# A change to a kernel

A Trainium2 kernel in raw Bass. Each change is traced through the code before it is run; then its result is given, and at the end why.

## The inputs

From the reference program:

~~~python
kernel_name = 'mk_macaron_d1_jaxref_r4_55c593'
_drawn_inputs = setup_inputs
def setup_inputs(seed: int=0):
    np.random.seed(seed)
    _w = jnp.asarray
    def _L0_attn_setup():
        import jax, jax.numpy as jnp
        import numpy as np
        B, L, D = (4, 512, 512)
        E, N, DT, DC = (1024, 16, 128, 4)
        EPS = 1e-05
        key = jax.random.key(seed)
        ks = jax.random.split(key, 12)
        s = lambda k, shape, scale: jax.random.normal(k, shape, jnp.float32) * scale
        return {'x': jax.random.normal(ks[0], (B, L, D), jnp.float32), 'norm_w': jnp.ones((D,), jnp.float32), 'W_skip': s(ks[1], (E, D), 0.02), 'W_in': s(ks[2], (E, D), 0.02), 'conv_w': s(ks[3], (E, 1, DC), 0.1), 'conv_b': jnp.zeros((E,), jnp.float32), 'Wd1': s(ks[4], (DT, E), 0.02), 'Wd2': s(ks[5], (E, DT), 0.02), 'bd2': jnp.zeros((E,), jnp.float32), 'WB': s(ks[6], (N, E), 0.02), 'WC': s(ks[7], (N, E), 0.02), 'A_log': s(ks[8], (E, N), 0.5), 'W_D': jnp.ones((E,), jnp.float32), 'W_out': s(ks[9], (D, E), 0.02)}
    _L0_attn_in = _L0_attn_setup()
    def _L0_ffn_setup():
        import jax, jax.numpy as jnp
        import numpy as np
        def _sparsify_2to4(h):
            B, S, I = h.shape
            g = h.reshape(B, S, I // 4, 4)
            a = jnp.abs(g)
            _, idx = jax.lax.top_k(a, 2)
            pos = jnp.arange(4)
            mask = (pos == idx[..., 0:1]) | (pos == idx[..., 1:2])
            return (g * mask.astype(g.dtype)).reshape(B, S, I)
        key = jax.random.key(seed)
        k1, k2, k3, k4 = jax.random.split(key, 4)
        B, S, H, I = (4, 512, 512, 2048)
        x = jax.random.normal(k1, (B, S, H), dtype=jnp.float32)
        w_gate = jax.random.normal(k2, (H, I), dtype=jnp.float32) / np.sqrt(H)
        w_up = jax.random.normal(k3, (H, I), dtype=jnp.float32) / np.sqrt(H)
        w_down = jax.random.normal(k4, (I, H), dtype=jnp.float32) / np.sqrt(I)
        return {'x': x, 'w_gate': w_gate, 'w_up': w_up, 'w_down': w_down}
    _L0_ffn_in = _L0_ffn_setup()
    _d = {'L0_attn_x': _L0_attn_in['x'], 'L0_attn_norm_w': _L0_attn_in['norm_w'], 'L0_attn_W_skip': _L0_attn_in['W_skip'], 'L0_attn_W_in': _L0_attn_in['W_in'], 'L0_attn_conv_w': _L0_attn_in['conv_w'], 'L0_attn_conv_b': _L0_attn_in['conv_b'], 'L0_attn_Wd1': _L0_attn_in['Wd1'], 'L0_attn_Wd2': _L0_attn_in['Wd2'], 'L0_attn_bd2': _L0_attn_in['bd2'], 'L0_attn_WB': _L0_attn_in['WB'], 'L0_attn_WC': _L0_attn_in['WC'], 'L0_attn_A_log': _L0_attn_in['A_log'], 'L0_attn_W_D': _L0_attn_in['W_D'], 'L0_attn_W_out': _L0_attn_in['W_out'], 'L0_ffn_w_gate': _L0_ffn_in['w_gate'], 'L0_ffn_w_up': _L0_ffn_in['w_up'], 'L0_ffn_w_down': _L0_ffn_in['w_down']}
    _x0 = _d['L0_attn_x']
    _d['L0_attn_x'] = jax.random.normal(jax.random.fold_in(jax.random.key(seed), 1), (8, 512, 512), dtype=_x0.dtype)
    del _x0
    return _d
def setup_inputs(seed=0):
    import zlib
    import numpy as np
    out = dict(_drawn_inputs(seed))
    spreads = {'L0_attn_norm_w': (1.0, 0.2),
     'L0_attn_conv_b': (0.0, 0.1),
     'L0_attn_bd2': (0.0, 0.1),
     'L0_attn_W_D': (1.0, 0.2)}
    factors = {}
    for name, (base, spread) in spreads.items():
        noise = np.random.default_rng([zlib.crc32(name.encode()), seed]).standard_normal(out[name].shape)
        drawn = base * np.exp(spread * noise) if base else spread * noise
        out[name] = jnp.asarray(drawn.astype(out[name].dtype))
    for name, factor in factors.items():
        out[name] = (out[name] * factor).astype(out[name].dtype)
    return out
~~~

## The kernel

This version passes the check below. Parts that the changes do not touch are left out, as marked.

~~~python
import numpy as np
import concourse.bass as bass
from concourse import mybir
from contextlib import ExitStack
B, L, D = 8, 512, 512
E, N, DT, DC = 1024, 16, 128, 4
I = 2048
P = 128
KD = D // P
KE = E // P
QUADS = I // (4 * P)
UNITS = N * KE
# ... lines 13 to 17 left out
EPS = 1e-05
C_NORM = 0
C_CW = C_NORM + KD
C_CB = C_CW + KE * DC
C_BD = C_CB + KE
C_AL = C_BD + KE
C_WD = C_AL + KE * N
SMALL = C_WD + KE
BANK_DT, BANK_BC = 0, 1
BANK_OUT = [(t + 2) % 4 for t in range(KD)]
# ... lines 28 to 36 stand in the diff
LOAD_H = 6 * STEP + 2
PROJECT = 5 * STEP + 6
class Walk:
    def __init__(self):
        self.n = {}
        self.reg = None
        self.start = None
        self.per = {}
    def count(self, name):
        return self.n.get(name, 0)
    def add(self, name, k=1):
        self.n[name] = self.count(name) + k
    def enter(self, reg, per):
        self.reg, self.per, self.start = reg, per, dict(self.n)
    def leave(self, reps):
        for name, v in self.n.items():
            d = v - self.start.get(name, 0)
            assert d == self.per.get(name, d), (name, d)
            self.n[name] = v + (reps - 1) * d
        self.reg = None
    def at(self, name, value=None):
        value = self.count(name) if value is None else value
        if self.reg is None or not self.per.get(name):
            return max(value, 0)
        return self.reg * self.per[name] + value
class Body:
    def __init__(self, b, ffn1, ffn2, scan, project, norm_next, reg=None, steps=8):
        self.b, self.reg = b, reg
        self.kinds = ([("G" if ffn1 else None)] * 4 + [("F" if ffn2 else None)] * 4)[8 - steps:]
        self.scan, self.project, self.norm_next = scan, project, norm_next
# ... lines 67 to 70 left out
        self.side = []
        self.at_tick = []
        for tick in range(self.ticks):
            s, q = divmod(tick, STEP)
            new = []
            if ffn2 and steps == 8 and tick in (NORM_F, NORM_F + 2):
                new.append(("mean" if tick == NORM_F else "var", "F"))
            if project and tick in (NORM_M, NORM_M + 2):
                new.append(("mean" if tick == NORM_M else "var", "M"))
            if q >= 4 and s > 0 and self.kinds[s - 1]:
                new.append(("down", s - 1, q - 4))
            if project and 0 <= tick - PROJECT < 2 * KE:
# ... lines 83 to 85 left out
            self.side += new
        passes = [(3 * KD if self.kinds[tick // STEP] else 2 * KD) + 4 * KD * len(self.at_tick[tick]) for tick in range(self.ticks)]
        self.lead = LEAD if scan else 0
        ends = [self.lead + (UNITS - LEAD) * sum(passes[:tick + 1]) // sum(passes) if scan else 0 for tick in range(self.ticks)]
        self.units_at = [range(a, b) for a, b in zip([self.lead] + ends, ends)]
        if norm_next:
            self.side += [("mean", "G"), ("var", "G")]
        if self.kinds[-1]:
            self.side += [("down", steps - 1, t) for t in range(KD)]
    def index(self, key):
        return self.side.index(key)
# ... lines 97 to 100 left out
def per_body():
    full = Body(1, True, True, True, True, True)
    per = {"product_ready": full.units + KD + START_JOBS, "side_ready": len(full.side)}
    banks = [BANK_DT, BANK_BC] + BANK_OUT + BANK_DL
    for k in range(4):
# ... lines 106 to 113 stand in the diff
        per[name] = KE
    per.update({"log_ready": 2, "delta_ready": 2, "du_ready": 2, "first_term_ready": CHUNKS, "gated_used": CHUNKS - 1})
    for k in range(SLOTS):
        per[f"unit_loaded_{k}"] = 16 * full.units // SLOTS
    for t in range(KD):
        per[f"down_loaded_{t}"] = 16 * 8
    for k in range(2):
        per[f"mam_loaded_{k}"] = 16 * ((KE + CHUNKS) // 2 + (k == 0))
        per[f"bc_loaded_{k}"] = 32 * N // 2
        per[f"u_stored_{k}"] = per[f"skip_stored_{k}"] = 16 * KE // 2
    for c in range(CHUNKS):
        per[f"y_loaded_{c}"] = 16
    per.update({"bc_stored": 16, "x_loaded": 16, "x1_loaded": 16, "x1_stored": 16, "res_f_free": 16,
                "u_loaded": 16, "skip_loaded": 16})
    return per
def build(nc, x_in, ffn_w, down_w, mam_w, out_w, wdt_in, wbc_in, wd2_in, small_in, out):
# ... lines 130 to 133 left out
    with ctx:
# ... lines 135 to 138 left out
        bc_dram = nc.dram_tensor("bc_dram", [2 * N, L], f32).ap()
# ... lines 140 to 146 left out
        wbc = sb("wbc", [P, KE, 2 * N])
# ... lines 148 to 151 left out
        G, H, F = (sb(name, [P, KD, L]) for name in ("res_g", "res_h", "res_f"))
        zhi = sb("zhi", [P, KD, L], r32)
        zlo = sb("zlo", [P, KD, L], r32)
        zm = sb("zm", [P, KD, L])
# ... lines 156 to 161 left out
        du = sb("du", [P, KE, L])
# ... lines 163 to 170 left out
        rt, rs = sq[:, 0, :], sq[:, 1, :]
        skb = [sq[:, k, :] for k in range(2)]
        raw = [y[:, k, :].rearrange("p (k m) -> p k m", k=KD) for k in range(RAWS)]
        bcs = pr[0][0:2 * N, :]
        dts = hs[0]
        soft = h[0]
        main = [pb(f"main{k}") for k in range(4)]
        side = [pb(f"side{k}") for k in range(2)]
        decay = [pb("decay0"), pb("decay1"), sb("decay2", [P, L])]
        sem = {name: ctx.enter_context(nc.semaphore(name)) for name in
               ["params_loaded", "const_ready", "aneg_ready", "high_ready", "split_ready", *PER,
                *(f"raw_loaded_{k}" for k in range(RAWS)), *(f"split_stored_{k}" for k in range(SLOTS))]}
# ... lines 183 to 205 left out
        def _(sp):
# ... lines 207 to 220 left out
            def store_out(body):
                for k in range(2):
                    sp.wait_ge(sem[f"side_read_{k}"], w.at(f"side_read_{k}"))
# ... lines 224 to 227 left out
            def run(body, prev):
                g0, s0, u0 = w.count("product_ready"), w.count("side_ready"), w.count("weighted_ready")
# ... lines 230 to 235 left out
                def load_down(s, t):
                    if body.kinds[s]:
                        if s and body.kinds[s - 1]:
                            sp.wait_ge(sem["side_ready"], w.at("side_ready", s0 + body.index(("down", s - 1, t)) + 1))
                        else:
                            sp.wait_ge(sem["side_ready"], w.at("side_ready", s0))
# ... lines 242 to 245 left out
                for tick in range(body.ticks):
# ... lines 247 to 256 left out
                    elif body.kinds[s]:
                        n = tick - STEP * body.first_step
                        if n + AHEAD < body.units:
                            sp.wait_ge(sem["product_ready"], w.at("product_ready", g0 + n))
# ... lines 261 to 268 left out
                    if body.project:
                        e, odd = divmod(tick - PROJECT + 2, 2)
                        if not odd and 0 <= e < KE:
                            if e < 2:
                                sp.wait_ge(sem["product_ready"], w.at("product_ready", g0))
                            else:
                                sp.wait_ge(sem["side_ready"], w.at("side_ready", s0 + body.index(("skip", e - 2)) + 1))
                            load_mam(e % 2, mam_w[e])
                        if tick == NORM_M + 2:
                            sp.wait_ge(sem["side_ready"], w.at("side_ready", s0 + body.index(("mean", "M")) + 1))
                            sp.dma_start(row_of(x1_dram, body, 1), G[:]).then_inc(sem["x1_stored"], 16)
                            w.add("x1_stored", 16)
                        if tick == PROJECT + 2 and body.norm_next:
                            sp.wait_ge(sem["x1_stored"], w.at("x1_stored"))
                            sp.wait_ge(sem["normed_ready"], w.at("normed_ready", n0 + (body.kinds[-1] is not None) + 1))
                            sp.dma_start(G[:], row_of(x_in, body, 2)).then_inc(sem["x_loaded"], 16)
# ... lines 285 to 289 left out
                if body.project:
                    for tick in range(body.ticks, PROJECT + 2 * KE + 6):
                        store_tiles(body, tick, s0, c0, uses)
                    w.add("u_ready", KE)
                tail(body, s0, u0, b1, uses)
            def store_tiles(body, tick, s0, c0, uses):
                e, odd = divmod(tick - PROJECT - 3, 2)
                if not odd and 0 <= e < KE:
                    k = body.index(("skip", e))
                    sp.wait_ge(sem[f"side_read_{k % 2}"], w.at(f"side_read_{k % 2}", uses[k % 2] + k // 2 + 1))
# ... lines 300 to 306 left out
            def tail(body, s0, u0, b1, uses):
                if body.project:
                    sp.wait_ge(sem["side_ready"], w.at("side_ready", s0 + body.index(("skip", KE - 2)) + 1))
                    load_mam(0, wdt_in)
                done = w.count("product_ready")
                if body.scan:
                    if body.project:
                        sp.wait_ge(sem["side_ready"], w.at("side_ready", s0 + body.index(("skip", KE - 1)) + 1))
                    else:
                        sp.wait_ge(sem["product_ready"], w.at("product_ready"))
                    load_mam(1, out_w[0])
                    if body.project:
                        sp.wait_ge(sem["product_ready"], w.at("product_ready", done + 1))
                    load_mam(0, out_w[1])
                if body.b < B:
                    sp.wait_ge(sem["product_ready"], w.at("product_ready"))
                    if body.split:
                        for k in range(SLOTS):
                            sp.wait_ge(sem[f"split_stored_{k}"], 16 * body.units // SLOTS)
                    for n in range(AHEAD):
# ... lines 327 to 333 stand in the diff
                    w.add("bank_read_1", 1 + BANK_DL.count(1))
                    sp.wait_ge(sem["bc_stored"], w.at("bc_stored"))
                    load_bc(0)
                    load_bc(1)
                if body.scan:
                    w.add("product_ready", KD)
                    w.add("bank_read_1")
                used = w.count("gated_used")
                for c in range(CHUNKS):
# ... lines 343 to 345 left out
                    elif body.scan:
                        sp.wait_ge(sem["product_ready"], w.at("product_ready"))
                    if body.project:
# ... lines 349 to 356 left out
                for k in range(2):
                    w.add(f"side_read_{k}", len(body.side) // 2)
                w.add("side_ready", len(body.side))
                w.add("normed_ready", ((body.kinds[-1] is not None) if len(body.kinds) == 8 else 0) + body.project + body.norm_next)
            def prologue():
                w.add("res_f_free", 16)
                for dst, src in ((small[:], small_in), (wbc[:], wbc_in), (wd2[:], wd2_in)):
                    sp.dma_start(dst, src).then_inc(sem["params_loaded"], 16)
                sp.dma_start(G[:], x_in[0]).then_inc(sem["x_loaded"], 16)
# ... lines 366 to 387 left out
            sp.wait_ge(sem["bc_stored"], w.at("bc_stored"))
        @block.tensor
        def _(pe):
            w = Walk()
            def product(bank, pairs, rows=P):
                name = f"bank_read_{bank}"
                pe.wait_ge(sem[name], w.at(name))
                w.add(name)
                for k, (lhsT, rhs) in enumerate(pairs):
                    mm = nc.tensor.matmul(main[bank][0:rows, :], lhsT, rhs, start=(k == 0), stop=(k == len(pairs) - 1))
                mm.then_inc(sem["product_ready"], 1)
                w.add("product_ready")
            def side_bank():
                k = w.count("side_ready") % 2
                pe.wait_ge(sem[f"side_read_{k}"], w.at(f"side_read_{k}"))
# ... lines 403 to 410 left out
            def variance():
                bank = side_bank()
                for half in range(2):
                    w.add("squares_ready")
                    pe.wait_ge(sem["squares_ready"], w.at("squares_ready"))
                    for k in range(2):
                        mm = nc.tensor.matmul(bank[:], ones[:], sq[:, k, :], start=(half + k == 0), stop=(half + k == 2))
                    if half == 0:
                        mm.then_inc(sem["squares_read"], 1)
                mm.then_inc(sem["side_ready"], 1)
            def mean(x):
# ... lines 422 to 425 left out
            def run_side(key):
                if key[0] == "mean":
                    if key[1] == "M":
                        for k in range(2):
                            pe.wait_ge(sem[f"side_read_{k}"], w.at(f"side_read_{k}"))
                    if key[1] == "F":
                        for bank in BANK_OUT:
                            pe.wait_ge(sem[f"bank_read_{bank}"], w.at(f"bank_read_{bank}", out_read[bank]))
# ... lines 434 to 436 left out
                elif key[0] == "down":
                    _, s, t = key
                    if t == 0:
                        w.add("hidden_ready")
                        pe.wait_ge(sem["hidden_ready"], w.at("hidden_ready"))
                    weights(f"down_loaded_{t}")
                    side_product([(wdown[t][:, j, :], h[s % 2][:, j, :]) for j in range(4)])
                else:
                    e = key[1]
                    part = 0 if key[0] == "in" else KD
                    if part == 0:
                        weights(f"mam_loaded_{e % 2}")
                        if e == 0:
                            pe.wait_ge(sem["normed_ready"], w.at("normed_ready"))
                    side_product([(wmam[e % 2][:, part + k, :], zm[:, k, :]) for k in range(KD)])
            out_read = {}
            def run(body, prev):
                for bank in range(4):
                    out_read[bank] = w.count(f"bank_read_{bank}")
                for tick in range(body.ticks):
                    s, q = divmod(tick, STEP)
                    if body.kinds[s]:
                        j, up_side = divmod(q, 2)
                        if tick == FINISH_F and len(body.kinds) == 8:
                            w.add("normed_ready")
                        if q == 0 and s % 4 == 0:
                            pe.wait_ge(sem["normed_ready"], w.at("normed_ready"))
# ... lines 464 to 468 left out
                        product(2 * (j % 2) + up_side, [(part[:, k, :], x[:, k, :]) for k in range(KD)
                                                        for part, x in ((hi, zhi), (hi, zlo), (lo, zhi))])
                    if body.project and tick == PROJECT:
                        w.add("normed_ready")
                    for key in body.at_tick[tick]:
                        run_side(key)
                if body.project:
                    w.add("u_loaded", 16)
# ... lines 477 to 486 stand in the diff
                    pe.wait_ge(sem["x_loaded"], w.at("x_loaded"))
                    run_side(("mean", "G"))
                if body.scan:
                    w.add("gated_ready", KE)
                    pe.wait_ge(sem["gated_ready"], w.at("gated_ready"))
                    project_out()
                if body.norm_next:
                    run_side(("var", "G"))
                    w.add("normed_ready")
# ... lines 496 to 498 left out
            def project_out():
                for bank in BANK_OUT:
                    pe.wait_ge(sem[f"bank_read_{bank}"], w.at(f"bank_read_{bank}"))
                    w.add(f"bank_read_{bank}")
                for e in range(KE):
# ... lines 504 to 506 left out
                    for t in range(KD):
                        mm = nc.tensor.matmul(main[BANK_OUT[t]][:], wmam[(c + 1) % 2][:, odd * KD + t, :], y[:, e, :],
                                              start=(e == 0), stop=(e == KE - 1))
                        if e == KE - 1:
                            mm.then_inc(sem["product_ready"], 1)
                            w.add("product_ready")
                    if odd and e < KE - 1:
                        mm.then_inc(sem["gated_used"], 1)
            def head(x):
                mean(x)
                variance()
                w.add("normed_ready")
            def prologue():
# ... lines 520 to 523 left out
                head(G)
            def epilogue(prev):
                for bank in BANK_OUT:
                    pe.wait_ge(sem[f"bank_read_{bank}"], w.at(f"bank_read_{bank}"))
# ... lines 528 to 530 left out
        def _(act):
            w = Walk()
            def squares(src, mean_at, half):
                if half == 0:
                    k = mean_at % 2
                    act.wait_ge(sem["normed_ready"], w.at("normed_ready"))
                    act.wait_ge(sem[f"side_read_{k}"], w.at(f"side_read_{k}", mean_at // 2 + 1))
                else:
# ... lines 539 to 547 stand in the diff
                w.add("product_ready")
                act.wait_ge(sem["product_ready"], w.at("product_ready"))
                act.wait_ge(sem[f"bank_read_{up_bank}"], w.at(f"bank_read_{up_bank}"))
                nc.scalar.activation(h[s % 2][:, j, :], main[gate][:], ACT.Silu).then_inc(sem[f"bank_read_{gate}"], 1)
                w.add(f"bank_read_{gate}")
                w.add("product_ready")
                w.add(f"bank_read_{up_bank}")
            def split_high(n):
                act.wait_ge(sem[f"raw_loaded_{n % RAWS}"], 16 * (n // RAWS + 1))
                if n >= SLOTS:
                    act.wait_ge(sem["product_ready"], n - SLOTS + 1)
                    act.wait_ge(sem[f"split_stored_{n % SLOTS}"], 16 * (n // SLOTS))
                nc.scalar.activation(wunit[n % SLOTS][:, 0], raw[n % RAWS], ACT.Copy).then_inc(sem["high_ready"], 1)
            def magnitude(s, j):
                up_bank = 2 * (j % 2) + 1
                act.wait_ge(sem[f"bank_read_{up_bank}"], w.at(f"bank_read_{up_bank}"))
                if j == 0:
                    act.wait_ge(sem["quad_compared"], w.at("quad_compared"))
                nc.scalar.activation(ab[:, j, :], h[s % 2][:, j, :], ACT.Abs).then_inc(sem["magnitude_ready"], 1)
                if j == 3:
                    w.add("quad_compared")
            def unit(u0, u):
                n, e = divmod(u, KE)
                act.wait_ge(sem["state_ready"], w.at("state_ready", u0 + u - RING + 1))
                nc.scalar.activation(decay[u % RING][:], delta[:, e, :], ACT.Exp, scale=aneg[:, e, n:n + 1]).then_inc(sem["decay_ready"], 1)
            def run(body, prev):
                u0, s0, c0 = w.count("state_ready"), w.count("side_ready"), w.count("conv_ready")
                k0 = w.count("skip_stored_0")
                if body.scan:
                    act.wait_ge(sem["delta_ready"], w.at("delta_ready"))
                def copy_in(e):
                    k = s0 + body.index(("in", e))
                    act.wait_ge(sem["side_ready"], w.at("side_ready", k + 1))
                    act.wait_ge(sem["conv_ready"], w.at("conv_ready", c0 + e - 1))
                    nc.scalar.activation(up[e % 2][:, DC - 1:], side[k % 2][:], ACT.Copy).then_inc(sem[f"side_read_{k % 2}"], 1)
                def silu_skip(e):
                    k = s0 + body.index(("skip", e))
                    act.wait_ge(sem["side_ready"], w.at("side_ready", k + 1))
                    act.wait_ge(sem[f"skip_stored_{e % 2}"], w.at(f"skip_stored_{e % 2}", k0 + 16 * (e // 2)))
                    nc.scalar.activation(skb[e % 2], side[k % 2][:], ACT.Silu).then_inc(sem[f"side_read_{k % 2}"], 1)
# ... lines 588 to 590 left out
                def project(tick):
                    e, odd = divmod(tick - PROJECT - 1, 2)
                    if not odd and 0 <= e < KE:
                        copy_in(e)
                    e, odd = divmod(tick - PROJECT - 2, 2)
                    if not odd and 0 <= e < KE:
                        silu_skip(e)
                    e, odd = divmod(tick - PROJECT - 4, 2)
# ... lines 599 to 606 stand in the diff
                    s, q = divmod(tick, STEP)
                    done = (s, q // 2 - 1) if q else (s - 1, 3)
                    done = done if q % 2 == 0 and tick and body.kinds[done[0]] else None
                    units = body.units_at[tick] if tick < body.ticks else range(0)
                    for u in units[:2]:
# ... lines 612 to 616 left out
                    if body.project:
                        project(tick)
                    for first, which, src in ((NORM_F, "F", zm), (NORM_M, "M", zm)):
                        if ("mean", which) in body.side:
                            if tick == first + 1:
                                squares(src, s0 + body.index(("mean", which)), 0)
# ... lines 623 to 629 stand in the diff
                        unit(u0, u)
                    if done:
                        magnitude(*done)
                    if body.scan and tick == LOAD_H:
                        if body.kinds[-1]:
                            k = s0 + body.index(("down", 4, KD - 1))
# ... lines 636 to 639 left out
                    if body.project and tick == NORM_M + 2:
                        w.add("x1_stored", 16)
                if body.project:
                    for k in range(2):
                        w.add(f"skip_stored_{k}", 16 * KE // 2)
                if body.scan:
                    for name in ("state_ready", "input_ready", "weighted_ready", "sum_ready"):
                        w.add(name, UNITS)
                if body.project:
                    for tick in range(body.ticks + 1, PROJECT + 2 * KE + 4):
                        project(tick)
# ... lines 651 to 655 left out
                    act.dma_start(du[:], u_dram).then_inc(sem["u_loaded"], 16)
                if body.scan:
                    act.wait_ge(sem["weighted_ready"], w.at("weighted_ready"))
                    act.wait_ge(sem["skip_stored_0"], w.at("skip_stored_0", k0))
                    act.wait_ge(sem["skip_stored_1"], w.at("skip_stored_1", k0))
                    act.dma_start(delta[:], row_of(skip_dram, body, 0)).then_inc(sem["skip_loaded"], 16)
                if body.project:
                    w.add("product_ready")
# ... lines 664 to 676 stand in the diff
                        act.wait_ge(sem["gated_ready"], w.at("gated_ready"))
                    softplus()
                if body.norm_next:
                    mean_at = s0 + body.index(("mean", "G"))
# ... lines 681 to 687 stand in the diff
                        w.add(f"bank_read_{bank}")
# ... lines 689 to 694 stand in the diff
                act.wait_ge(sem["side_ready"], w.at("side_ready", w.count("side_ready")))
                for half in range(2):
                    es = slice(half * KE // 2, (half + 1) * KE // 2)
                    for e in range(es.start, es.stop):
                        w.add("product_ready")
                        act.wait_ge(sem["product_ready"], w.at("product_ready"))
                        nc.scalar.activation(delta[:, e, :], main[BANK_DL[e]][:], ACT.Identity,
                                             bias=small[:, C_BD + e:C_BD + e + 1]).then_inc(sem[f"bank_read_{BANK_DL[e]}"], 1)
                        w.add(f"bank_read_{BANK_DL[e]}")
                    for e in range(es.start, es.stop):
                        act.wait_ge(sem[f"bank_read_{BANK_DL[e]}"], w.at(f"bank_read_{BANK_DL[e]}"))
                    if half:
                        act.wait_ge(sem["delta_ready"], w.at("delta_ready"))
                    nc.scalar.activation(soft[:], delta[:, es, :], ACT.Abs).then_inc(sem["log_step"], 1)
                    w.add("log_step")
                    act.wait_ge(sem["log_step"], w.at("log_step"))
                    nc.scalar.activation(soft[:], soft[:], ACT.Exp, scale=-1.0).then_inc(sem["log_step"], 1)
                    w.add("log_step")
                    act.wait_ge(sem["log_step"], w.at("log_step"))
# ... lines 714 to 724 stand in the diff
                    w.add(f"side_read_{k}")
            def prologue():
                act.wait_ge(sem["params_loaded"], 16 * PARAMS)
                nc.scalar.activation(aneg[:], small[:, C_AL:C_AL + KE * N].rearrange("p (e n) -> p e n", n=N),
                                     ACT.Exp).then_inc(sem["aneg_ready"], 1)
# ... lines 730 to 734 left out
                head(zm)
            def epilogue(prev):
                head(zm)
            batches(act, w, run, prologue, epilogue)
        @block.vector
        def _(dve):
            w = Walk()
            def own(ins):
                ins.then_inc(sem["dve_step"], 1)
                w.add("dve_step")
                dve.wait_ge(sem["dve_step"], w.at("dve_step"))
            def centre(k, at, x):
                dve.wait_ge(sem["side_ready"], w.at("side_ready", at + 1))
                nc.vector.tensor_tensor(zm[:], x[:], side[k][:].unsqueeze(1).broadcast_to([P, KD, L]),
# ... lines 749 to 761 stand in the diff
                nc.vector.tensor_tensor(zlo[:], zm[:], zhi[:], ALU.subtract).then_inc(sem["normed_ready"], 1)
                w.add("normed_ready")
            def split_low(n):
                dve.wait_ge(sem["high_ready"], n + 1)
                nc.vector.tensor_tensor(wunit[n % SLOTS][:, 1], raw[n % RAWS], wunit[n % SLOTS][:, 0],
                                        ALU.subtract).then_inc(sem["split_ready"], 1)
# ... lines 768 to 776 stand in the diff
                last.then_inc(sem["normed_ready"], 1)
                w.add("normed_ready")
            def pair(s, j):
                gate, up_bank = 2 * (j % 2), 2 * (j % 2) + 1
                w.add("product_ready", 2)
                w.add(f"bank_read_{gate}")
                dve.wait_ge(sem["product_ready"], w.at("product_ready"))
                dve.wait_ge(sem[f"bank_read_{gate}"], w.at(f"bank_read_{gate}"))
                nc.vector.tensor_tensor(h[s % 2][:, j, :], main[up_bank][:], h[s % 2][:, j, :],
                                        ALU.mult).then_inc(sem[f"bank_read_{up_bank}"], 1)
                w.add(f"bank_read_{up_bank}")
            def magnitudes():
                w.add("magnitude_ready", 4)
                dve.wait_ge(sem["magnitude_ready"], w.at("magnitude_ready"))
                dve.wait_ge(sem["hidden_ready"], w.at("hidden_ready"))
            def compare_with(i):
                m, first = 3 - i, (0, 3, 5)[i]
                ins = nc.vector.tensor_tensor(cmp[:, first:first + m, :], ab[:, i:i + 1, :].broadcast_to([P, m, L]),
                                              ab[:, i + 1:4, :], ALU.is_ge)
                if i == 2:
                    ins.then_inc(sem["quad_compared"], 1)
                    w.add("quad_compared")
                    dve.wait_ge(sem["quad_compared"], w.at("quad_compared"))
            def count_wins():
                nc.vector.tensor_tensor(wins[:, 0:2, :], cmp[:, 1:4:2, :], cmp[:, 2:5:2, :], ALU.add)
                own(nc.vector.tensor_tensor(wins[:, 2:4, :], cmp[:, 1:3, :], cmp[:, 3:5, :], ALU.add))
# ... lines 803 to 805 left out
                own(nc.vector.tensor_tensor(wins[:, 3, :], cmp[:, 5, :], wins[:, 3, :], ALU.add))
            def select(s, members):
                tests = ((ALU.is_ge, 2.0), (ALU.is_ge, 1.0), (ALU.is_ge, 0.0), (ALU.is_le, 1.0))
                for i in members:
                    op, least = tests[i]
                    ins = nc.vector.scalar_tensor_tensor(h[s % 2][:, i, :], wins[:, i, :], least, h[s % 2][:, i, :], op, ALU.mult)
                    if i == 3:
                        ins.then_inc(sem["hidden_ready"], 1)
# ... lines 814 to 828 left out
            def add_down(body, s0, s, t):
# ... lines 830 to 833 left out
                if s % 4:
                    before = s0 + body.index(("down", s - 1, t))
                    dve.wait_ge(sem[f"side_read_{before % 2}"], w.at(f"side_read_{before % 2}", before // 2 + 1))
                dve.wait_ge(sem["side_ready"], w.at("side_ready", k + 1))
                nc.vector.scalar_tensor_tensor(dst[:, t, :], side[k % 2][:], 0.5, src[:, t, :],
                                               ALU.mult, ALU.add).then_inc(sem[f"side_read_{k % 2}"], 1)
            def convolve(body, s0, e, c0, v0):
                k = s0 + body.index(("in", e))
                dve.wait_ge(sem[f"side_read_{k % 2}"], w.at(f"side_read_{k % 2}", k // 2 + 1))
# ... lines 843 to 846 left out
                for k in range(1, DC):
                    ins = nc.vector.scalar_tensor_tensor(c[:], x[:, k:k + L], tap(k), c[:], ALU.mult, ALU.add)
                    if k < DC - 1:
                        own(ins)
# ... lines 851 to 857 left out
            def times_c(u0, u):
# ... lines 859 to 863 left out
                dve.wait_ge(sem["sum_ready"], w.at("sum_ready", u0 + u - RING + 1))
# ... lines 865 to 871 left out
            def end_last(prev, u):
                s0 = w.count("side_ready") - len(prev.side)
                if prev.scan and u == ADD_OUT:
                    w.add("x1_loaded", 16)
                    dve.wait_ge(sem["x1_loaded"], w.at("x1_loaded"))
                    for t in range(KD):
                        w.add("product_ready")
                        dve.wait_ge(sem["product_ready"], w.at("product_ready"))
                        bank = BANK_OUT[t]
                        nc.vector.tensor_tensor(H[:, t, :], main[bank][:], H[:, t, :], ALU.add).then_inc(sem[f"bank_read_{bank}"], 1)
                        w.add(f"bank_read_{bank}")
                if prev.norm_next:
                    var_at = s0 + prev.index(("var", "G"))
# ... lines 885 to 893 stand in the diff
                    for t in range(KD):
                        add_down(prev, s0, len(prev.kinds) - 1, t)
                    if prev.kinds[-1] == "F":
                        w.add("res_f_free", 16)
            def run_unit(u0, u):
# ... lines 899 to 901 left out
            def run(body, prev):
                u0, s0, c0, v0 = (w.count(n) for n in ("state_ready", "side_ready", "conv_ready", "u_stored_0"))
                norms = {}
                for which in "FMG":
                    if ("mean", which) in body.side:
                        norms[which] = s0 + body.index(("mean", which)), s0 + body.index(("var", which))
                for u in range(body.lead):
                    end_last(prev, u)
# ... lines 910 to 912 left out
                for tick in range(body.ticks + 1):
# ... lines 914 to 917 left out
                    if tick:
                        for key in body.at_tick[tick - 1]:
                            if key[0] == "down":
                                add_down(body, s0, key[1], key[2])
# ... lines 922 to 927 left out
                        split_low(tick + AHEAD)
                    if "F" in norms:
                        mean_at, var_at = norms["F"]
                        if tick == NORM_F + 1:
                            centre(mean_at % 2, mean_at, H)
# ... lines 933 to 941 stand in the diff
                    if "M" in norms:
                        mean_at, var_at = norms["M"]
                        if tick == NORM_M + 1:
                            centre(mean_at % 2, mean_at, G)
# ... lines 946 to 954 stand in the diff
                            convolve(body, s0, e, c0, v0)
                    sparse = s and body.kinds[s - 1]
                    if sparse:
                        sparsify(s, q, 0)
                    for u in units[1:2]:
# ... lines 960 to 964 left out
                if body.scan:
                    times_c(u0, UNITS - 1)
                    for name in ("state_ready", "decay_ready", "input_ready", "weighted_ready", "sum_ready"):
                        w.add(name, UNITS)
                tail(body, s0, c0, v0, norms)
                if body.b == B:
                    end_last(body, ADD_LAST)
            def tail(body, s0, c0, v0, norms):
# ... lines 973 to 975 left out
                if body.scan:
                    dve.wait_ge(sem["sum_ready"], w.at("sum_ready"))
# ... lines 978 to 982 left out
                if body.project:
                    for tick in range(body.ticks, PROJECT + 2 * KE + 2):
                        e, odd = divmod(tick - PROJECT - 2, 2)
                        if not odd and 0 <= e < KE:
                            convolve(body, s0, e, c0, v0)
# ... lines 988 to 994 left out
                if body.project:
                    w.add("product_ready", 2)
                    for bank in (BANK_DT, BANK_BC):
                        w.add(f"bank_read_{bank}")
                if body.norm_next:
                    mean_at, _ = norms["G"]
                    centre(mean_at % 2, mean_at, G)
                if body.project:
                    w.add("product_ready", KE)
                    for bank in BANK_DL:
                        w.add(f"bank_read_{bank}")
                    for half in range(2):
                        es = slice(half * KE // 2, (half + 1) * KE // 2)
                        w.add("log_ready")
                        dve.wait_ge(sem["log_ready"], w.at("log_ready"))
                        nc.vector.scalar_tensor_tensor(delta[:, es, :], delta[:, es, :], 0.0, soft[:],
                                                       ALU.max, ALU.add).then_inc(sem["delta_ready"], 1)
                        w.add("delta_ready")
                        dve.wait_ge(sem["delta_ready"], w.at("delta_ready"))
                        nc.vector.tensor_tensor(du[:, es, :], delta[:, es, :], du[:, es, :], ALU.mult).then_inc(sem["du_ready"], 1)
                w.add("side_ready", len(body.side))
                for k in range(2):
                    w.add(f"side_read_{k}", len(body.side) // 2)
            def head(x):
                at = w.count("side_ready")
                w.add("side_ready", 2)
                for k in range(2):
# ... lines 1022 to 1029 stand in the diff
                dve.wait_ge(sem["params_loaded"], 16 * PARAMS)
                dve.wait_ge(sem["const_ready"], 3)
                dve.wait_ge(sem["x_loaded"], 16)
                for n in range(AHEAD):
                    split_low(n)
                head(G)
            def epilogue(prev):
                for u in range(LEAD):
                    end_last(prev, u)
# ... lines 1039 to 1041 left out
        def _(pool):
            w = Walk()
            def scan_input(u0, u):
# ... lines 1045 to 1047 left out
                    pool.wait_ge(sem["du_ready"], w.at("du_ready"))
# ... lines 1049 to 1052 left out
                nc.gpsimd.tensor_tensor(db[u % RING][:], du[:, e, :], Bb[n % 2][:], ALU.mult).then_inc(sem["input_ready"], 1)
            def sum_states(u0, u):
# ... lines 1055 to 1059 left out
                pool.wait_ge(sem["sum_ready"], w.at("sum_ready", u0 + u - KE + 1))
                nc.gpsimd.tensor_tensor(y[:, e, :], y[:, e, :], pr[u % RING][:], ALU.add).then_inc(sem["sum_ready"], 1)
            def run(body, prev):
# ... lines 1063 to 1073 left out
            def prologue():
                nc.gpsimd.memset(F[:, 0, 0:1], 0.0).then_inc(sem["res_f_free"], 16)
                nc.gpsimd.memset(ones[:], 1.0 / D).then_inc(sem["const_ready"], 1)
                for k in range(2):
                    nc.gpsimd.memset(up[k][:, 0:DC - 1], 0.0).then_inc(sem["const_ready"], 1)
# ... lines 1079 to 1081 left out
def kernel(L0_attn_x, L0_attn_norm_w, L0_attn_W_skip, L0_attn_W_in, L0_attn_conv_w, L0_attn_conv_b, L0_attn_Wd1,
# ... lines 1083 to 1095 left out
    wbc = over_e(np.concatenate([a(L0_attn_WB), a(L0_attn_WC)]))
# ... lines 1097 to 1110 left out
~~~

## The check

Each version is built for the chip and then run in the instruction-level simulator with its race detector on. The run must end, and the outputs must be finite and agree with the reference within bounds. A version can fail by a data race, a semaphore race, a deadlock, NaN or inf, wrong values, a read of memory that it has not written, or a refusal by the build. The simulator fills memory that was never written with NaN and refuses most reads of bytes that still belong to an earlier tile.

## Change 1, to the kernel above

~~~diff
--- before.py
+++ after.py
@@ -28,9 +28,9 @@
 BANK_DL = [(e + 2) % 4 for e in range(KE)]
 START_JOBS = 2 + KE
 CHUNKS = KE // 2
-LEAD = 16
-ADD_OUT, VARIANCE_G, INVERSE_G, SCALE_G, SPLIT_G, ADD_LAST = 7, 9, 11, 13, 14, 15
-ROOT_G = 10
+LEAD = 20
+ADD_OUT, VARIANCE_G, INVERSE_G, SCALE_G, SPLIT_G, ADD_LAST = 12, 13, 15, 16, 17, 18
+SQUARES_G, ROOT_G = 11, 14
 NORM_F = 3 * STEP
 FINISH_F = 4 * STEP
 NORM_M = 5 * STEP
@@ -106,8 +106,8 @@
         per[f"bank_read_{k}"] = full.units // 4 + banks.count(k)
     for k in range(2):
         per[f"side_read_{k}"] = len(full.side) // 2
-    per.update({"magnitude_ready": 32, "quad_compared": 8, "hidden_ready": 8, "squares_ready": 6, "squares_read": 3, "variance_ready": 3,
-                "root_ready": 3, "normed_ready": 3, "dve_step": 1 + 2 * 2 + 8 * 2 + KE * (DC - 1), "log_step": 4})
+    per.update({"magnitude_ready": 32, "quad_compared": 8, "hidden_ready": 8, "squares_ready": 6, "squares_read": 3,
+                "root_ready": 3, "normed_ready": 3, "dve_step": 1 + 3 + 2 * 2 + 8 * 2 + KE * (DC - 1), "log_step": 4})
     for name in ("decay_ready", "input_ready", "state_ready", "weighted_ready", "sum_ready"):
         per[name] = UNITS
     for name in ("conv_ready", "u_ready", "gated_ready"):
@@ -327,7 +327,7 @@
                         load_unit(n)
                 w.add("bank_read_1", body.units // 4)
                 if body.project:
-                    sp.wait_ge(sem["bank_read_1"], w.at("bank_read_1", w.count("bank_read_1") + 1))
+                    sp.wait_ge(sem["bank_read_1"], w.at("bank_read_1", w.count("bank_read_1") + 2))
                     sp.dma_start(bc_dram, bcs).then_inc(sem["bc_stored"], 16)
                     w.add("bc_stored", 16)
                     w.add("product_ready", START_JOBS)
@@ -477,10 +477,10 @@
                     pe.wait_ge(sem["u_loaded"], w.at("u_loaded"))
                     weights("mam_loaded_0")
                     product(BANK_DT, [(wmam[0][:, e, :], du[:, e, :]) for e in range(KE)])
-                    product(BANK_BC, [(wbc[:, e, :], du[:, e, :]) for e in range(KE)], rows=2 * N)
-                if body.project:
                     pe.wait_ge(sem[f"bank_read_{BANK_DT}"], w.at(f"bank_read_{BANK_DT}"))
                     for e in range(KE):
+                        if e == KE // 2:
+                            product(BANK_BC, [(wbc[:, k, :], du[:, k, :]) for k in range(KE)], rows=2 * N)
                         product(BANK_DL[e], [(wd2[:, e * P:(e + 1) * P], dts[:])])
                 if body.norm_next:
                     w.add("x_loaded", 16)
@@ -539,9 +539,9 @@
                     w.add("squares_read")
                     act.wait_ge(sem["squares_read"], w.at("squares_read"))
                 nc.scalar.activation(sq[:], src[:, 2 * half:2 * half + 2, :], ACT.Square).then_inc(sem["squares_ready"], 1)
-            def root():
-                w.add("variance_ready")
-                act.wait_ge(sem["variance_ready"], w.at("variance_ready"))
+            def root(var_at):
+                k = var_at % 2
+                act.wait_ge(sem[f"side_read_{k}"], w.at(f"side_read_{k}", var_at // 2 + 1))
                 nc.scalar.activation(rt, rt, ACT.Sqrt).then_inc(sem["root_ready"], 1)
             def silu(s, j):
                 gate, up_bank = 2 * (j % 2), 2 * (j % 2) + 1
@@ -599,8 +599,10 @@
                     if not odd and 0 <= e < KE:
                         silu_u(e)
                 for u in range(body.lead):
+                    if u == SQUARES_G and prev.norm_next:
+                        squares(zm, s0 - len(prev.side) + prev.index(("mean", "G")), 1)
                     if u == ROOT_G and prev.norm_next:
-                        root()
+                        root(s0 - len(prev.side) + prev.index(("var", "G")))
                         w.add("normed_ready")
                     unit(u0, u)
                 for tick in range(body.ticks + 1):
@@ -623,7 +625,7 @@
                             if tick == first + 2:
                                 squares(src, s0 + body.index(("mean", which)), 1)
                             if tick == first + 3:
-                                root()
+                                root(s0 + body.index(("var", which)))
                             if tick == (FINISH_F if which == "F" else PROJECT):
                                 w.add("normed_ready")
                     for u in units[2:]:
@@ -664,13 +666,6 @@
                     act.wait_ge(sem["product_ready"], w.at("product_ready"))
                     nc.scalar.activation(dts[:], main[BANK_DT][:], ACT.Copy).then_inc(sem[f"bank_read_{BANK_DT}"], 1)
                     w.add(f"bank_read_{BANK_DT}")
-                    w.add("product_ready")
-                    act.wait_ge(sem["product_ready"], w.at("product_ready"))
-                    act.wait_ge(sem["sum_ready"], w.at("sum_ready"))
-                    act.wait_ge(sem["bc_stored"], w.at("bc_stored"))
-                    nc.scalar.activation(bcs, main[BANK_BC][0:2 * N, :], ACT.Copy).then_inc(sem[f"bank_read_{BANK_BC}"], 1)
-                    w.add(f"bank_read_{BANK_BC}")
-                    w.add("bc_stored", 16)
                 if body.project:
                     if body.scan:
                         w.add("gated_ready", KE)
@@ -681,7 +676,6 @@
                     for k in range(2):
                         act.wait_ge(sem[f"skip_stored_{k}"], w.at(f"skip_stored_{k}"))
                     squares(zm, mean_at, 0)
-                    squares(zm, mean_at, 1)
                 if body.scan:
                     w.add("product_ready", KD)
                     for bank in BANK_OUT:
@@ -689,6 +683,14 @@
                 w.add("side_ready", len(body.side))
                 for k in range(2):
                     w.add(f"side_read_{k}", len(body.side) // 2)
+            def copy_bc():
+                w.add("product_ready")
+                act.wait_ge(sem["product_ready"], w.at("product_ready"))
+                act.wait_ge(sem["sum_ready"], w.at("sum_ready"))
+                act.wait_ge(sem["bc_stored"], w.at("bc_stored"))
+                nc.scalar.activation(bcs, main[BANK_BC][0:2 * N, :], ACT.Copy).then_inc(sem[f"bank_read_{BANK_BC}"], 1)
+                w.add(f"bank_read_{BANK_BC}")
+                w.add("bc_stored", 16)
             def softplus():
                 if w.count("log_ready"):
                     act.wait_ge(sem["delta_ready"], w.at("delta_ready"))
@@ -714,11 +716,13 @@
                     nc.scalar.activation(soft[:], soft[:], ACT.Ln, bias=1.0).then_inc(sem["log_ready"], 1)
                     w.add("log_ready")
                     w.add("delta_ready")
+                    if half == 0:
+                        copy_bc()
             def head(x):
                 mean_at = w.count("side_ready")
                 squares(x, mean_at, 0)
                 squares(x, mean_at, 1)
-                root()
+                root(mean_at + 1)
                 w.add("side_ready", 2)
                 w.add("normed_ready")
                 for k in range(2):
@@ -749,13 +753,12 @@
                                         ALU.subtract).then_inc(sem[f"side_read_{k}"], 1)
             def add_eps(k, at):
                 dve.wait_ge(sem["side_ready"], w.at("side_ready", at + 1))
-                nc.vector.tensor_scalar(rt, side[k][:], EPS, None, ALU.add).then_inc(sem["variance_ready"], 1)
-            def inverse(k):
+                nc.vector.tensor_scalar(rt, side[k][:], EPS, None, ALU.add).then_inc(sem[f"side_read_{k}"], 1)
+            def inverse():
                 w.add("root_ready")
                 dve.wait_ge(sem["root_ready"], w.at("root_ready"))
-                nc.vector.reciprocal(rs, rt).then_inc(sem[f"side_read_{k}"], 1)
-            def scale(k, at):
-                dve.wait_ge(sem[f"side_read_{k}"], w.at(f"side_read_{k}", at // 2 + 1))
+                own(nc.vector.reciprocal(rs, rt))
+            def scale():
                 own(nc.vector.tensor_tensor(zm[:], zm[:], rs.unsqueeze(1).broadcast_to([P, KD, L]), ALU.mult))
             def split_input():
                 own(nc.vector.tensor_copy(zhi[:], zm[:]))
@@ -768,9 +771,8 @@
             def rms_eps(k, at):
                 dve.wait_ge(sem["side_ready"], w.at("side_ready", at + 1))
                 own(nc.vector.tensor_scalar(rt, side[k][:], EPS, EPS, ALU.add, ALU.mult))
-                nc.vector.tensor_tensor(rt, rt, side[k][:], ALU.add).then_inc(sem["variance_ready"], 1)
-            def finish_mamba(k, at):
-                dve.wait_ge(sem[f"side_read_{k}"], w.at(f"side_read_{k}", at // 2 + 1))
+                nc.vector.tensor_tensor(rt, rt, side[k][:], ALU.add).then_inc(sem[f"side_read_{k}"], 1)
+            def finish_mamba():
                 for k in range(KD):
                     last = nc.vector.scalar_tensor_tensor(zm[:, k, :], zm[:, k, :], small[:, C_NORM + k:C_NORM + k + 1],
                                                           rs, ALU.mult, ALU.mult)
@@ -885,9 +887,9 @@
                     if u == VARIANCE_G:
                         add_eps(var_at % 2, var_at)
                     if u == INVERSE_G:
-                        inverse(var_at % 2)
+                        inverse()
                     if u == SCALE_G:
-                        scale(var_at % 2, var_at)
+                        scale()
                     if u == SPLIT_G:
                         split_input()
                 if prev.kinds[-1] and u == ADD_LAST:
@@ -933,9 +935,9 @@
                         if tick == NORM_F + 3:
                             add_eps(var_at % 2, var_at)
                         if tick == NORM_F + 4:
-                            inverse(var_at % 2)
+                            inverse()
                         if tick == NORM_F + 6:
-                            scale(var_at % 2, var_at)
+                            scale()
                         if tick == FINISH_F:
                             dve.wait_ge(sem["product_ready"], w.at("product_ready"))
                             split_input()
@@ -946,9 +948,9 @@
                         if tick == NORM_M + 3:
                             rms_eps(var_at % 2, var_at)
                         if tick == NORM_M + 4:
-                            inverse(var_at % 2)
+                            inverse()
                         if tick == NORM_M + 5:
-                            finish_mamba(var_at % 2, var_at)
+                            finish_mamba()
                     if body.project:
                         e, odd = divmod(tick - PROJECT - 2, 2)
                         if not odd and 0 <= e < KE:
@@ -1022,8 +1024,8 @@
                     w.add(f"side_read_{k}")
                 centre(at % 2, at, x)
                 add_eps((at + 1) % 2, at + 1)
-                inverse((at + 1) % 2)
-                scale((at + 1) % 2, at + 1)
+                inverse()
+                scale()
                 split_input()
             def prologue():
                 w.add("res_f_free", 16)
~~~

### Trace

1. The hunks in order.
- `LEAD` goes from 16 to 20. The end-of-body places move to units 11 to 18, and `SQUARES_G` is new.
- `variance_ready` leaves the counts, and `dve_step` gains 3.
- SP waits for `bank_read_1` at +2, no longer +1, before `bc_stored`.
- PE moves the `BANK_BC` product between delta products 3 and 4.
- `root` takes `var_at` and waits on `side_read`.
- ACT lead: half 1 of `squares` for G moves here from the tail.
- Ticks: `root` gets its index.
- ACT: the copy to `bcs` becomes `copy_bc`, called in `softplus` after half 0.
- DVE: `add_eps` and `rms_eps` raise `side_read`; `inverse` uses `own`; `scale` and `finish_mamba` lose their waits.

2. Banks of the start jobs. `BANK_DL` is 2,3,0,1,2,3,0,1. PE order is now DT(0), DL0(2), DL1(3), DL2(0), DL3(1), BC(1), DL4(2), DL5(3), DL6(0), DL7(1). ACT consumes DT, DL0..3, BC, DL4..7. The `product_ready` steps match one for one. `product` waits `w.at("bank_read_1")` before each reuse, so BC waits for the DL3 read and DL7 for the BC read. On bank 1 SP needs the second read after the units: DL3 is +1 and BC is +2, so +2 is right. The following `w.add("bank_read_1", 1 + BANK_DL.count(1))` adds 3, as before.

3. Can these form a cycle? `copy_bc` stands after the half 0 Ln, and nothing between the DL3 read and it waits on PE beyond BC. BC needs only the DL3 read. DL4, DL5 and DL6 need the reads of DL0, DL1 and DL2, and DL7 needs `copy_bc`. Half 1 on ACT waits for `delta_ready` from DVE half 0, which needs `log_ready` half 0 and, where G is centred, the mean. PE gives that mean after DL7, and DL7 does not need half 1. No cycle.

4. What does the moved BC product read, and who writes it? It reads `du[:, k, :]` for k = 0..7, the raw u. DVE overwrites the same bytes in its tail: `nc.vector.tensor_tensor(du[:, es, :], delta[:, es, :], du[:, es, :], ALU.mult)`, with half 0 covering tiles 0..3. Before the change, ACT waited for BC's `product_ready` and copied it before `softplus`, so `log_ready` implied that BC had finished. Now half 0 raises `log_ready` on the Ln, and `copy_bc` follows it. `log_ready` = first half therefore proves only DL0..DL3.

5. Is there another order from BC to that write? When `body.norm_next`, DVE first runs `centre(mean_at % 2, mean_at, G)`, which waits `side_ready` for the mean of G. PE issues that mean after all of DL and BC. The Trainium skill's TensorE page says matmuls start and complete in program order, so this wait covers BC. Such bodies are ordered.

6. And a body with `project` but not `norm_next`? SP guards the G load, inside `if body.project:`, with `if tick == PROJECT + 2 and body.norm_next`, and both tails test the two flags separately. The last of the 8 sequences must be projected with no following x to normalise, since `row_of(x_in, body, 2)` would have no row. `batches` is left out, but those guards point to such a body. There DVE does only `w.add("product_ready", 2)` and `w.add("product_ready", KE)`, with no wait, then `log_ready`, the max-add, its own `delta_ready`, and the write to `du[:, 0:4, :]`. The printed chain is PE DL3, ACT reads, Abs, Exp, Ln, DVE. PE BC branches off after DL3's read and joins only at `copy_bc`. Lines 988 to 994 on DVE are left out, but they precede the `softplus` work and were not altered; a wait for BC is not shown.

7. By time, ACT runs three passes of 2048 columns and DVE one before the write, while BC streams eight matmuls of 512 columns. The read may finish first, so values may come out right. Nothing orders it, however: the Trainium overview says engines run in parallel and synchronise only by semaphores. Half 1's write is covered, as its `log_ready` follows `copy_bc` on ACT, which waited for BC.

8. Squares half 1 at unit 11. It waits `squares_read`, which PE raises after half 0 in the previous tail. PE then blocks until unit 11, but `project_out` stands before `run_side(("var", "G"))`, so DVE's `ADD_OUT` at 12 is fed. DVE's `add_eps` at 13 needs the variance, which needs ACT before unit 11. `root` before ACT's unit 14 needs DVE at 13, which needs only decays up to 13. `inverse` at 15 needs that root. No cycle. `zm` is rewritten by `scale` at 16, after the square read it.

9. `side_read` raised early. `add_eps` is the last reader of the side bank; in `rms_eps` the second instruction, which reads it last, carries the increment. `root(var_at)` waits `var_at // 2 + 1` on the parity bank and then reads `rt`, written by that same instruction. `own(reciprocal)` makes DVE wait before `scale` reads `rs`. Three inverses per body (F, M, G) give +3 on `dve_step`, as the hunk says.

10. `LEAD` 20 puts units 16..19, n = 2, into the lead. The tail preloads only `load_bc(0)` and `load_bc(1)`; where SP loads row 2 lies in left-out lines. Whether that load is tied to a unit inside `units_at`, which now starts at 20, cannot be read. This stays a possible hang, not a finding.

11. Weighing. The BC read of `du` against DVE's half 0 write is unordered on the printed lines in the projecting body without `norm_next`, and the mean of G closes it in the others. The unseen `load_bc` placement is the lesser risk. The forecast is that the race detector reports `du`, read by PE and written by DVE.

Verdict before the run: it fails with a data race (chance of passing: 20 in 100).

### Result

The version failed with a data race.

~~~text
RaceCondition: Single-core race (core 0)
WRITE(du) without proper synchronization with prior op READ(du) which is PE instruction #7317, but this WRITE is only synchronized with PE instructions through #7316.
Prior Instruction I-7600 :  PE Matmult wait:S[bank_read_1]>=140 out=[dt.float32@main1_set:[[512, 32], [1, 512]]] in=[dt.float32@du_set:[[4096, 128], [1, 512]], dt.float32@wbc_set:[[256, 128], [1, 32]]] start_tensor_calc=True stop_tensor_calc=False tile_size=(128, 32) tile_position=(0, 0) 
Current Instruction I-18809 : DVE TensorTensor wait:S[delta_ready]>=15 out=[dt.float32@du_set:[[4096, 128], [1, 2048]]] in=[dt.float32@delta_set:[[4096, 128], [1, 2048]], dt.float32@du_set:[[4096, 128], [1, 2048]]] op=AluOpType.mult  update:S[du_ready]++1
~~~

## Trying a fix

Steps 4 and 6 found it. PE #7317 is BC's first matmul into main1, and #7316 ends DL3, the last that `log_ready` covers. DVE's `delta_ready` >= 15 marks half 0 of the eighth projection. DVE needs a wait for the sixth start job.

~~~diff
--- before.py
+++ after.py
@@ -1003,5 +1003,7 @@
                     centre(mean_at % 2, mean_at, G)
                 if body.project:
-                    w.add("product_ready", KE)
+                    w.add("product_ready", KE // 2)
+                    dve.wait_ge(sem["product_ready"], w.at("product_ready"))
+                    w.add("product_ready", KE // 2)
                     for bank in BANK_DL:
                         w.add(f"bank_read_{bank}")
~~~

The tail has already counted 2 jobs; 4 more make 6: DT, DL0 to DL3 and BC. That wait precedes both writes to `du`, and BC needs only ACT's read of DL3, so no cycle arises. Later increments come from PE in order, and the body total stays 10. The left-out placement of the load of B and C row 2 remains a risk, though the eighth projection was reached, which makes an earlier hang unlikely. Chance of passing: 86 in 100.

The patched version passed the check.

The pass confirms that a DVE wait for the sixth start job orders BC's read before the write to `du`; the patched version was not run on a chip. The patch cures the fault and keeps the moved BC. It also holds back half 0's max-add on `delta`, which BC never touches. A wait just before the first `du` multiply would do without that extra order.

## Why change 1 failed

The deciding rule comes from the skill's overview: engines run in parallel and are ordered only by semaphores, and unsynchronised access to the same memory is a real hazard. Before the change, ACT waited for BC's `product_ready` and copied it ahead of `softplus`, so `log_ready` implied that BC was done. A chip could feed overwritten values to BC; how often is not run.

The trace in hindsight. The deciding steps 4 and 6 hold, and steps 5 and 7 rightly cleared the other bodies and half 1.

Step 6 inferred its body from guards, since `batches` is left out, and rested on unprinted DVE lines holding no wait for BC; the message bears out the latter. Step 10's doubt over `load_bc` rested on left-out lines. The patched version keeps `LEAD` at 20 and ran to its end, so that was no hang in the simulator. Its pass also shows no reported fault in the moved squares, early `side_read` or bank order of steps 2, 3, 8 and 9, though no run tested those hunks alone.

To carry over. When a product is moved later on PE, or its evacuation later on ACT, check each engine that overwrites the product's inputs in place: its wait may have covered that read only through the old order, and a flag-dependent wait may still cover all bodies but one.
